# A change to a kernel

A Trainium2 kernel in Tile. Each change is traced through the code before it is run; then its result is given, and at the end why.

## The inputs

From the reference program:

~~~python
kernel_name = 'mk_conv_preact_d4_conv_nchw256_f1c7cb'
~~~

The reference program's inputs, by name, type and shape:

~~~text
x: float32 [4, 256, 56, 56]
L0_conv_reduce_w: float32 [64, 256]
L0_conv_reduce_b: float32 [64]
L0_conv_span_w: float32 [784, 64]
L0_conv_span_b: float32 [784]
L1_conv_w1: float32 [256, 256, 3, 3]
L1_conv_g1: float32 [256]
L1_conv_b1: float32 [256]
L1_conv_rm1: float32 [256]
L1_conv_rv1: float32 [256]
L1_conv_w2: float32 [256, 256, 3, 3]
L1_conv_g2: float32 [256]
L1_conv_b2: float32 [256]
L1_conv_rm2: float32 [256]
L1_conv_rv2: float32 [256]
L2_conv_w1: float32 [64, 256]
L2_conv_bn1_gamma: float32 [64]
L2_conv_bn1_beta: float32 [64]
L2_conv_bn1_mean: float32 [64]
L2_conv_bn1_var: float32 [64]
L2_conv_w2: float32 [784, 64]
L2_conv_b2: float32 [784]
L2_conv_bn2_gamma: float32 [256]
L2_conv_bn2_beta: float32 [256]
L2_conv_bn2_mean: float32 [256]
L2_conv_bn2_var: float32 [256]
L3_conv_W: float32 [256, 256]
L3_conv_b: float32 [256]
~~~

## The kernel

This version passes the check below. Parts that the changes do not touch are left out, as marked.

~~~python
from contextlib import ExitStack
import numpy as np
import concourse.bass as bass
import concourse.tile as tile
from concourse import mybir
from concourse._compat import with_exitstack
from concourse.masks import make_identity
F32 = mybir.dt.float32
AF = mybir.ActivationFunctionType
ALU = mybir.AluOpType
PSUM = bass.MemoryType.PSUM
DRAM = bass.MemoryType.DRAM
P = 128
B, C, H, W = 4, 256, 56, 56
NB = C // P
HW = H * W
PAD = 3
HP, WP = H + 2 * PAD, W + 2 * PAD
R = 64
G, GC = 16, 16
GB = P // GC
KK = 7
CR = 8
NCHUNK = H // CR
GN_EPS = 1e-5
BN_EPS = 1e-5
TY, TX = 3, 8
QY, QX = TY + KK - 1, TX + KK - 1
Q = QY * QX
NTY, NTX = -(-H // TY), W // TX
NT = NTY * NTX
TP = TY * TX
NSB = 7
HS = NSB * QY
ZF = (TY - 1) * QX + TX - 1
ZN = ZF + Q
PB = 3
ROWS_H = 9
NH = -(-H // ROWS_H)
O_PARTS = ((4, (0, 5), 5, 30), (2, (10,), 9, 26))
NXW = 3
WT, WPOS = W // 4, 6
CV_ROWS = 20
C1_ROWS = [(0, 20), (20, 38), (38, 56)]
C2_ROWS = [(0, 16), (16, 36), (36, 56)]
ST_ROWS = 4
(L1_G1, L1_B1, L1_M1, L1_V1, L1_G2, L1_B2, L1_M2, L1_V2, L2_G, L2_B, L2_M, L2_V, L3_B) = range(13)
(L0_RB, L2_G1, L2_B1, L2_M1, L2_V1) = range(5)
def run(g):
    for _ in g:
        pass
# ... lines 52 to 71 left out
):
    nc = tc.nc
    const = ctx.enter_context(tc.tile_pool(name="const", bufs=1))
    small = ctx.enter_context(tc.tile_pool(name="small", bufs=3))
    dram = ctx.enter_context(tc.tile_pool(name="dram", bufs=1, space=DRAM))
    arena = ctx.enter_context(tc.tile_pool(name="arena", bufs=1))
    def new_block():
        return arena.tile([P, HW], F32, name="xs", bufs=3)
    def new_h():
        return arena.tile([P, NT * TP], F32, name="hp")
    xv = x.rearrange("b (cb p) h w -> b cb p (h w)", p=P)
    ov = out.rearrange("b (cb p) h w -> b cb p (h w)", p=P)
    def stage(n):
        return [
            [dram.tile([P, HW], F32, name=f"x{n}_{b}_{cb}") for cb in range(NB)] for b in range(B)
        ]
    src = [[[xv[b, cb] for cb in range(NB)] for b in range(B)], stage(1), stage(2), stage(3)]
    z2_dram = dram.tile([P, G // 2, ZN], F32, name="z2_dram")
    zb2_dram = dram.tile([Q, G, TP], F32, name="zb2_dram")
    m_dram = [[dram.tile([NCHUNK, CR * W], F32, name=f"m{b}_{cb}") for cb in range(NB)] for b in range(B)]
    sf_dram = [dram.tile([NCHUNK, CR * W], F32, name=f"sf{b}") for b in range(B)]
    gavg_sb = const.tile([P, P], F32, name="gavg_sb")
    nc.scalar.dma_start(gavg_sb, gavg)
    ident_sb = const.tile([P, P], F32, name="ident_sb")
    make_identity(nc, ident_sb)
    cp = const.tile([P, NB, 13], F32, name="cp")
    nc.scalar.dma_start(cp, cpar.rearrange("(cb p) n -> p cb n", p=P))
    rp = const.tile([P, 5], F32, name="rp")
    for i in range(2):
        nc.scalar.dma_start(rp[i * R : (i + 1) * R, :], rpar)
    mhalf = const.tile([P, NB], F32, name="mhalf")
    nc.gpsimd.memset(mhalf, -0.5)
    def rsqrt_eps(dst, s, eps):
        nc.vector.tensor_scalar_add(dst, s, eps)
        nc.gpsimd.tensor_tensor(dst, dst, mhalf[:, : dst.shape[1]], ALU.pow)
    def by_channel(i):
        return cp[:, :, i]
    def by_row(i):
        return rp[:, i : i + 1]
    bn = {}
    def batch_norms():
        folds = (
            ("1", by_channel, L1_G1, L1_B1, L1_M1, L1_V1, NB),
            ("2", by_channel, L1_G2, L1_B2, L1_M2, L1_V2, NB),
            ("4", by_channel, L2_G, L2_B, L2_M, L2_V, NB),
            ("3", by_row, L2_G1, L2_B1, L2_M1, L2_V1, 1),
        )
        for name, par, _, _, _, var, n in folds:
            bn["s" + name] = const.tile([P, n], F32, name=f"bn{name}_s")
            bn["t" + name] = const.tile([P, n], F32, name=f"bn{name}_t")
            rsqrt_eps(bn["s" + name], par(var), BN_EPS)
        yield
        par_of = bn["par"] = {}
        for n in (2, 4):
            par_of[n] = const.tile([P, n], F32, name=f"par{n}_sb")
            nc.vector.tensor_reduce(
                par_of[n],
                ident_sb.rearrange("p (a e i) -> p e a i", e=n, i=GC),
                mybir.AxisListType.XY,
                ALU.add,
            )
            yield
        for i in range(3):
            for name, par, gamma, beta, mean, _, _ in folds:
                s, t = bn["s" + name], bn["t" + name]
                if i == 0:
                    nc.vector.tensor_mul(s, s, par(gamma))
                elif i == 1:
                    nc.vector.tensor_mul(t, par(mean), s)
                else:
                    nc.vector.tensor_sub(t, par(beta), t)
            yield
        s4 = bn["s4"]
        bn["s4"] = {}
        for n in (2, 4):
            bn["s4"][n] = const.tile([P, n, NB], F32, name=f"s4_{n}")
            for i in range(n):
                nc.vector.tensor_scalar_mul(bn["s4"][n][:, i, :], s4, par_of[n][:, i : i + 1])
            yield
    norm_sb = const.tile([P, 4, B, 2, NB], F32, name="norm_sb")
    norms = [[[norm_sb[:, i, b, k, :] for k in range(2)] for b in range(B)] for i in range(4)]
    def new_sums(n, pool, bufs=2):
        return pool.tile([P, n, 6], F32, name="st", bufs=bufs)
    def norm_steps(st, one_bank, layer, b, cb):
        rstd, shift = (t[:, cb : cb + 1] for t in norms[layer][b])
        mv = small.tile([P, 2], F32, name="mv")
        nc.vector.bn_aggr(mv, st)
        yield
        ps = one_bank()
        nc.tensor.matmul(ps[:, 0:1], gavg_sb, mv[:, 0:1], start=True, stop=True)
        yield
        gm = small.tile([P, 1], F32, name="gm")
        nc.vector.tensor_copy(gm, ps[:, 0:1])
        d = small.tile([P, 1], F32, name="d")
        nc.vector.tensor_sub(d, mv[:, 0:1], gm)
        nc.vector.tensor_mul(d, d, d)
        nc.vector.tensor_add(d, d, mv[:, 1:2])
        yield
        ps = one_bank()
        nc.tensor.matmul(ps[:, 0:1], gavg_sb, d, start=True, stop=True)
        yield
        rsqrt_eps(rstd, ps[:, 0:1], GN_EPS)
        yield
        nc.vector.scalar_tensor_tensor(shift, gm, -1.0, rstd, ALU.mult, ALU.mult)
        yield
    def mark():
        return len(nc.cur_bb.bb.instructions)
    def in_order(since):
        last = {}
        for i in nc.cur_bb.bb.instructions[since:]:
            if i.engine in last:
                tc.add_manual_dep(
                    i,
                    last[i.engine].name,
                    mybir.DependencyInfo(mybir.DependencyClass.NoSync, mybir.DependencyReason.DATA),
                    reason="program order",
                )
            last[i.engine] = i
    def field(t):
        return t[:, ZF : ZF + KK * QX].rearrange("p (y x) -> p y x", x=QX)[:, :, :KK]
    def load_block(dst, block, parts=(NCHUNK,)):
        j = 0
        for n in parts:
            at = slice(j * CR * W, (j + n) * CR * W)
            nc.sync.dma_start(dst[:, at], block[:, at])
            j += n
    def involution_layer(layer, xin, xout, red, span, sb, xs_of, ahead=None, pending=None):
        with ExitStack() as es:
            wpool = es.enter_context(tc.tile_pool(name="iw", bufs=1))
            big = es.enter_context(tc.tile_pool(name="ibig", bufs=1))
            work = es.enter_context(tc.tile_pool(name="iwork", bufs=2))
            banks = es.enter_context(tc.tile_pool(name="banks", bufs=4, space=PSUM))
            def two_banks():
                return banks.tile([P, 2, 512], F32, name="ps")
            def one_bank():
                return two_banks()[:, 0, :]
            def warm(n, by):
                ps = one_bank()
                for _ in range(n):
                    nc.tensor.matmul(ps[:, :P], ident_sb, by, start=True, stop=True)
            def load(b, cb, parts=(NCHUNK,)):
                xs_of[b, cb] = new_block()
                load_block(xs_of[b, cb], xin[b][cb], parts)
            since = mark()
            if layer == 0:
                load(0, 0, (4, 3))
                load(0, 1, (2, 2, 2, 1))
                nc.scalar.copy(norm_sb[:, 3, B - 1, 1, :], mhalf)
            red_sb = wpool.tile([P, NB, 2, R], F32, name="red_sb")
            def load_red():
                for i in range(2):
                    eng = nc.gpsimd if layer == 0 else nc.scalar
                    eng.dma_start(red_sb[:, :, i], red.rearrange("(cb p) r -> p cb r", p=P))
            if layer == 2:
                load_red()
            z_sb = wpool.tile([P, G // 2, ZN], F32, name="z_sb")
            zb_sb = wpool.tile([Q, G, TP], F32, name="zb_sb")
            def make_tables(z_sb, zb_sb, span, sb, scratch, eng, parts):
                n = NB * KK * KK * GB
                taps = scratch[:, :n].rearrange("p (cb k g) -> p cb k g", cb=NB, g=GB)
                for i in range(2):
                    for cb in range(NB):
                        eng.dma_start(taps[i * R : (i + 1) * R, cb], span[cb * R : (cb + 1) * R])
                bias_g = scratch[:, n : n + KK * KK].rearrange("p (y x) -> p y x", y=KK)
                bias_f = scratch[:, n + KK * KK : n + KK * KK + ZN]
                nc.gpsimd.memset(z_sb, 0.0)
                nc.gpsimd.memset(bias_f, 0.0)
                for i in range(2):
                    eng.dma_start(
                        bias_g[i * R : i * R + G].rearrange("g y x -> g (y x)"),
                        sb.rearrange("(g i) k -> g i k", i=GC)[:, 0, :],
                    )
                yield
                for i in range(2):
                    half = slice(i * R, (i + 1) * R)
                    for cb in range(NB):
                        m = GB // 2
                        for gp in range(m):
                            nc.scalar.copy(
                                field(z_sb[half, cb * m + gp, :]),
                                taps[half, cb, :, 2 * gp + i].rearrange("p (y x) -> p y x", x=KK),
                            )
                            yield
                for i in range(2):
                    half = slice(i * R, i * R + G)
                    nc.scalar.copy(field(bias_f[half]), bias_g[half])
                yield
                n = TP // parts
                zb = zb_sb.rearrange("q g (k i) -> q i k g", i=2)
                for p0 in range(0, TP, n):
                    pair = two_banks()
                    for p in range(p0, p0 + n):
                        k, i = divmod(p - p0, 2)
                        half = slice(i * R, i * R + G)
                        z0 = ZF - p // TX * QX - p % TX
                        nc.tensor.matmul(
                            pair[:Q, i, k * G : (k + 1) * G],
                            bias_f[half, z0 : z0 + Q],
                            ident_sb[half, half],
                            start=True,
                            stop=True,
                        )
                    nc.scalar.copy(
                        zb[:, :, p0 // 2 : (p0 + n) // 2],
                        pair[:Q, :, : n // 2 * G].rearrange("q i (k g) -> q i k g", g=G),
                    )
                    yield
            def sums(b, cb):
                st = new_sums(NCHUNK, work, 3)
                sums_of[b, cb] = st
                for j in range(NCHUNK):
                    nc.vector.bn_stats(st[:, j, :], xs_of[b, cb][:, j * CR * W : (j + 1) * CR * W])
                    yield
            sums_of = {}
# ... lines 286 to 288 left out
            strip_sb = wpool.tile([P, HS, QX], F32, name="strip_sb")
# ... lines 290 to 310 left out
            def window(ty):
                k, j = divmod(ty, TY)
                return (0, NSB, 2 * NSB - 1)[j] + k
            def next_windows():
# ... lines 315 to 317 left out
                xw = work.tile([Q, NTY, P], F32, name="xw", bufs=NXW)
# ... lines 319 to 331 left out
            def bottleneck(b):
                rstd, shift = norms[layer][b]
                redn = work.tile([P, NB, 2, R], F32, name="redn", bufs=1)
# ... lines 335 to 349 left out
                hb = small.tile([P, 1], F32, name="hb")
# ... lines 351 to 357 left out
                for j in range(0, NH, 2):
# ... lines 359 to 375 left out
                    for i, m in enumerate(halves):
                        rows = min(ROWS_H, H - (j + i) * ROWS_H)
                        a0, n = (j + i) * ROWS_H // TY, -(-rows // TY)
                        for py in range(min(rows, TY)):
                            dst = hp[m, py, :, a0 : a0 + n, :]
                            if layer == 0:
                                nc.scalar.activation(dst, s[m, py, :, :n, :], AF.Identity, bias=hb[m])
                            else:
                                nc.scalar.activation(
                                    dst, s[m, py, :, :n, :], AF.Relu, bias=hb[m], scale=bn["s3"][m]
                                )
                        if len(halves) > 1:
# ... lines 388 to 390 left out
            def begin():
                steps = lambda g, n: [next(g) for _ in range(n)]
                tables = make_tables(z_sb, zb_sb, span, sb, new_block(), nc.gpsimd, 1)
                next(tables)
                load_red()
                hp = new_h().rearrange("p (y x a t) -> p y x a t", y=TY, x=TX, t=NTX)
                nc.gpsimd.memset(strip_sb, 0.0)
                nc.gpsimd.memset(hp[:, TY - 1, :, NTY - 1, :], 0.0)
                h_of[0] = hp
                folds = batch_norms()
                sums0, sums1 = sums(0, 0), sums(0, 1)
                redn = work.tile([P, NB, 2, R], F32, name="redn", bufs=1)
                rstd, shift = norms[0][0]
                next(folds)
                steps(tables, 17)
                warm(8, xs_of[0, 0][:, :P])
                steps(sums0, NCHUNK)
                norm = norm_of(0, 0, 0, sums_of[0, 0])
                steps(norm, 2)
                next(folds)
                steps(norm, 1)
                warm(2, ident_sb)
                steps(norm, 1)
                steps(folds, 2)
                steps(norm, 1)
                steps(sums1, 2)
                steps(norm, 1)
                nc.vector.tensor_scalar_mul(redn[:, 0], red_sb[:, 0], rstd[:, 0:1])
                steps(sums1, NCHUNK - 2)
                next(tables)
                warm(8, ident_sb)
                pairs = [two_banks() for _ in range(4)]
                bank = pairs[3][:, 1, :]
                norm = norm_steps(sums_of[0, 1], lambda: bank, 0, 0, 1)
                def products(j, ci):
                    y0 = j * ROWS_H
                    rows = min(ROWS_H, H - y0)
                    nc.tensor.matmul(
                        pairs[j // 2][:, j % 2, : rows * W],
                        redn[:, ci].rearrange("p i r -> p (i r)"),
                        xs_of[0, ci][:, y0 * W : (y0 + rows) * W],
                        start=(ci == 0),
                        stop=(ci == NB - 1),
                    )
                for j in range(NH):
                    products(j, 0)
                steps(norm, 2)
                next(folds)
                steps(norm, 2)
                next(folds)
                steps(norm, 2)
                nc.vector.tensor_scalar_mul(redn[:, 1], red_sb[:, 1], rstd[:, 1:2])
                for ci in range(NB):
                    nc.tensor.matmul(
                        bank[:, 1:2],
                        red_sb[:, ci].rearrange("p i r -> p (i r)"),
# ... lines 447 to 450 left out
                hb = small.tile([P, 1], F32, name="hb")
                nc.vector.tensor_add(hb, bank[:, 1:2], by_row(L0_RB))
                for j in range(NH):
                    products(j, 1)
                    rows = min(ROWS_H, H - j * ROWS_H)
                    a0, n = j * ROWS_H // TY, -(-rows // TY)
                    s = pairs[j // 2][:, j % 2, : ROWS_H * W].rearrange("p (a y t x) -> p y x a t", y=TY, t=NTX, x=TX)
                    for py in range(min(rows, TY)):
                        dst = hp[:, py, :, a0 : a0 + n, :]
                        if (j + py) % 2 == 0:
                            nc.scalar.activation(dst, s[:, py, :, :n, :], AF.Identity, bias=hb)
                        else:
                            nc.vector.tensor_scalar_add(dst, s[:, py, :, :n, :], hb)
                return folds
            def tap_matrices(b, cb, hooks):
                hp = h_of[b]
                kt = big.tile([Q, GB, TP // PB, NT, PB], F32, name="kt")
                for n in range(GB // 2 * TP // PB):
                    gp, pb = divmod(n, TP // PB)
                    ps = two_banks()
                    for k in range(PB):
                        py, px = divmod(pb * PB + k, TX)
                        z0 = ZF - py * QX - px
                        for i in range(2):
                            nc.tensor.matmul(
                                ps[:Q, i, k * NT : (k + 1) * NT],
                                z_sb[i * R : (i + 1) * R, cb * GB // 2 + gp, z0 : z0 + Q],
                                hp[i * R : (i + 1) * R, py, px].rearrange("p a t -> p (a t)"),
                                start=True,
                                stop=True,
                            )
                    g0, p0 = 2 * gp, pb * PB
                    if n % 4 == 1:
                        for i in range(2):
                            for k in range(PB):
                                nc.scalar.activation(
                                    kt[:, g0 + i, pb, :, k],
                                    ps[:Q, i, k * NT : (k + 1) * NT],
                                    AF.Identity,
                                    bias=zb_sb[:, cb * GB + g0 + i, p0 + k : p0 + k + 1],
                                )
                    else:
                        nc.vector.tensor_tensor(
                            kt[:, g0 : g0 + 2, pb],
                            ps[:Q, :, : PB * NT].rearrange("q i (k t) -> q i t k", k=PB),
                            zb_sb[:, cb * GB + g0 : cb * GB + g0 + 2, p0 : p0 + PB]
                            .unsqueeze(2)
                            .to_broadcast([Q, 2, NT, PB]),
                            ALU.add,
                        )
                    for h in hooks.get(n, ()):
                        h()
                return kt
            def apply(b, cb, kt, tx, xw):
                img = xs_of[b, cb].rearrange("p (h w) -> p h w", w=W)
                y0 = 0
                for ng, tys, nty, rows in O_PARTS:
# ... lines 508 to 523 left out
                    un = work.tile([P, 2, O_PARTS[0][3] // 2 * TX], F32, name="un")
# ... lines 525 to 542 left out
            if layer == 2:
                sin_sb = wpool.tile([H, H], F32, name="sin_sb")
                nc.sync.dma_start(sin_sb, cs[:, H:])
                cs2_sb = wpool.tile([P, W], F32, name="cs2_sb")
                nc.sync.dma_start(cs2_sb, cs2)
                cmean = wpool.tile([P, 32], F32, name="cmean")
                nc.gpsimd.memset(cmean, 1.0 / C)
                one = wpool.tile([P, 1], F32, name="one")
                nc.gpsimd.memset(one, 1.0)
                m2_of = [wpool.tile([H, W], F32, name=f"m2_{cb}") for cb in range(NB)]
                half = wpool.tile([P, H], F32, name="half")
                nc.gpsimd.memset(half, 0.0)
                first_of, cf_of = {}, {}
            def gx_tile():
                return work.tile([P, CR * W], F32, name="gx", bufs=3)
            def dead(b, cb, at, n):
                if b < B - 1:
                    return xs_of[b, cb][:, at : at + n]
                if None not in xs_of:
                    xs_of[None] = new_block()
                return xs_of[None][:, at : at + n]
            def channel_mean(b, cb):
                xs = xs_of[b, cb]
                rstd, shift = norms[3][b]
                if cb == 0:
                    first_of[b] = small.tile([P, NB], F32, name="first")
# ... lines 569 to 577 left out
                for k, t in enumerate((rstd, shift)):
                    c = small.tile([P, 32], F32, name=f"mean{k}", bufs=1)
# ... lines 580 to 592 left out
                add = small.tile([P, 1], F32, name="add")
# ... lines 594 to 603 left out
            def gate_factors(b):
# ... lines 605 to 607 left out
                cf = small.tile([P, NB], F32, name="cf")
# ... lines 609 to 642 left out
                scale = small.tile([P, NB], F32, name="gscale")
                bias = small.tile([P, NB], F32, name="gbias")
# ... lines 645 to 649 left out
                sf = small.tile([H, W], F32, name="sf", bufs=1)
# ... lines 651 to 654 left out
            def gate_chunk(b, j, cb):
                rstd, shift = norms[3][b]
                at = slice(j * CR * W, (j + 1) * CR * W)
                if cb == 0:
                    sf_of[b] = work.tile([P, CR * W], F32, name="sfb", bufs=2)
# ... lines 660 to 664 left out
                xn = work.tile([P, CR * W], F32, name="gn", bufs=1)
# ... lines 666 to 675 left out
            def last_ones():
                by = ident_sb[:, : CR * CR]
                for i, axes in enumerate(("p (j r) -> p r j", "p (j r) -> p j r")):
                    last_xn[i] = dead(B - 1, NB - 1, 6 * CR * W + 128 + i * CR, CR)
                    nc.vector.tensor_reduce(last_xn[i], by.rearrange(axes, r=CR), mybir.AxisListType.X, ALU.add)
# ... lines 681 to 733 left out
            def last_gates(b):
                rstd, shift = norms[3][b]
                inv = small.tile([P, 1], F32, name="inv", bufs=1)
                nc.vector.reciprocal(inv, rstd[:, 1:2])
                cfx = small.tile([P, 1], F32, name="cfx", bufs=1)
                nc.vector.tensor_add(cfx, cf_of[b][:, 1:2], inv)
                back = small.tile([P, 1], F32, name="back", bufs=1)
                nc.vector.scalar_tensor_tensor(back, shift[:, 1:2], -1.0, inv, ALU.mult, ALU.mult)
                ps = one_bank()
                nc.tensor.matmul(ps[:H, :W], half, cs2_sb, start=True, stop=True)
                rows = dead(b, NB - 1, 0, CR * W)[:H]
                nc.vector.tensor_tensor(
                    rows.rearrange("y (r w) -> y r w", r=CR),
                    ps[:H, :W].unsqueeze(1).to_broadcast([H, CR, W]),
                    last_xn[0][:H].unsqueeze(2).to_broadcast([H, CR, W]),
                    ALU.mult,
                )
                for j in range(NCHUNK):
                    at = slice(j * CR * W, (j + 1) * CR * W)
                    sf = one_bank()[:, : CR * W]
                    nc.tensor.matmul(sf, last_xn[1][:H, j : j + 1].to_broadcast([H, P]), rows, start=True, stop=True)
                    for cb in range(NB):
                        xs, xn = xs_of[b, cb][:, at], last_xn[j, cb]
                        f = cfx if cb == 1 else cf_of[b][:, cb : cb + 1]
                        nc.vector.scalar_tensor_tensor(xn, sf, f, xn, ALU.add, ALU.mult)
                        if cb == 0:
                            nc.gpsimd.tensor_tensor(xs, xs, xn, ALU.add)
                            nc.gpsimd.dma_start(ov[b, cb][:, at], xs)
                        else:
                            nc.scalar.activation(xs, xn, AF.Identity, bias=back)
                            nc.sync.dma_start(ov[b, cb][:, at], xs)
            def step(g):
                return lambda: next(g, None)
            def place(hooks, g, at):
                for n in at:
                    hooks.setdefault(n, []).append(step(g))
            def norm_of(layer, b, cb, st):
                return norm_steps(st, one_bank, layer, b, cb)
            hooks0 = {}
            if layer == 0:
                place(hooks0, begin(), (2, 5))
            else:
                since = mark()
                nc.sync.dma_start(z_sb, z2_dram)
                nc.sync.dma_start(zb_sb, zb2_dram)
                run(bottleneck(0))
                hooks0[3] = list(pending[0])
            next_strip()
            for i in range(NXW):
                hooks0.setdefault(2 + 5 * i, []).extend((next_windows, next_strip))
            def last_column(sums):
                return lambda: sums(NTX - 1)
            def load_step(b, cb):
                return lambda: load(b, cb)
            chunks, begun = [], [0, 0]
            def advance(i):
                def go():
                    if begun[i] < len(chunks):
                        next(chunks[begun[i]], None)
                        begun[i] += 1
                return go
            next_load, next_gate = (advance(i) for i in range(2))
            def tables2():
                scratch = room["rows"] = new_block()
                n0 = NB * KK * KK * GB + KK * KK + ZN
                z2 = scratch[:, n0 : n0 + G // 2 * ZN].rearrange("p (g z) -> p g z", g=G // 2)
                n0 += G // 2 * ZN
                zb2 = scratch[:Q, n0 : n0 + G * TP].rearrange("p (g t) -> p g t", g=G)
                yield from make_tables(z2, zb2, span2, sb2, scratch, nc.sync, 6)
                nc.sync.dma_start(z2_dram, z2)
                nc.sync.dma_start(zb2_dram, zb2)
                yield
            prev = None
            for u, (b, cb) in enumerate(units):
                hooks = hooks0 if u == 0 else {}
                if prev is not None:
                    pb, pc, st, last_sums = prev
                    hooks.setdefault(1, []).append(last_column(last_sums))
                    place(hooks, norm_of(layer + 1, pb, pc, st), (2, 6, 7, 11, 12, 13))
                    if layer == 2 and u < 3:
                        g = norm_of(2, B - 1, u - 1, pending[1][u - 1])
# ... lines 815 to 826 left out
                if b + 1 < B:
                    n = 16 if layer == 0 else (26, 21)[cb]
                    hooks.setdefault(n, []).append(load_step(b + 1, cb))
                if layer == 0 and cb == 1 and b + 1 < B:
                    place(hooks, norm_of(0, b + 1, 0, sums_of[b + 1, 0]), (15, 19, 20, 24, 25, 26))
                last_image = layer == 0 and b == B - 1
                if last_image and cb == 0:
                    g2 = tables2()
                    place(hooks, g2, (16,))
                elif last_image:
                    place(hooks, g2, (3, 6, 10, 14, 18, 22, 23))
                    hooks.setdefault(28, []).append(ahead[0])
                kt = tap_matrices(b, cb, hooks)
                early = [[] for _ in range(NTX)]
                late = [[] for _ in range(NTX)]
# ... lines 842 to 850 left out
                            def norm_last():
                                yield from norm_of(0, b + 1, 1, sums_of[b + 1, 1])
# ... lines 853 to 879 left out
                st = small.tile([P, NTX, 6], F32, name="st_last", bufs=1) if last else new_sums(NTX, work, 3)
                img = xs_of[b, cb].rearrange("p (h w) -> p h w", w=W)
                def column_sums(tx, st=st, img=img):
                    nc.vector.bn_stats(st[:, tx, :], img[:, :, tx * TX : (tx + 1) * TX])
# ... lines 884 to 898 left out
            if layer == 2:
# ... lines 900 to 909 left out
                for _ in range(2):
                    next(normed)
                next(factors)
                run(normed)
                for _ in range(2):
                    next(factors)
                last_gates(b)
            in_order(since)
            return st
    room = {}
    def load_rows(i, xin):
        y0, y1 = C1_ROWS[i % 3]
        lo, hi = max(0, y0 - 1), min(H, y1 + 1)
        n = (CV_ROWS + 2) * W
        for ci in range(NB):
            dst = room["rows"][:, ci * n : ci * n + (hi - lo) * W]
            nc.sync.dma_start(dst, xin[i // 3][ci][:, lo * W : hi * W])
    def raw_weights(ci, part, parts, eng):
        n = 9 * C // parts
        t = room["h" if ci == 0 else "v2"]
        w = wc1[ci * P : (ci + 1) * P].rearrange("c k n -> c (k n)")
        eng.dma_start(t[:, part * n : (part + 1) * n], w[:, part * n : (part + 1) * n])
    def begin_conv():
        room["v2"] = new_block()
        load_rows(0, src[1])
        raw_weights(1, 0, 1, nc.sync)
    def begin_weights(part):
        if part == 0:
            room["h"] = new_h()
        raw_weights(0, part, 3, nc.scalar)
    def conv_layer(xin, xout, st, ahead):
        with ExitStack() as es:
            wpool = es.enter_context(tc.tile_pool(name="cw", bufs=1))
            work = es.enter_context(tc.tile_pool(name="cwork", bufs=2))
            mm_ps = es.enter_context(tc.tile_pool(name="cmm_ps", bufs=8, space=PSUM))
            def one_bank():
                return mm_ps.tile([P, 512], F32, name="mm")
            tt, stt = nc.vector.tensor_tensor, nc.vector.scalar_tensor_tensor
            KS, K2 = (1, 2, 3, 4, 0, 5), (1, 2, 3)
            u1_sb = wpool.tile([P, NB, 3, WPOS, C], F32, name="u1_sb")
            ux_sb = wpool.tile([P, NB, len(K2), C], F32, name="ux_sb")
            u2_sb = wpool.tile([P, NB, 3, WPOS, C], F32, name="u2_sb")
            room["xr"] = new_block()
            NY, NX = NB * CV_ROWS * WT, CV_ROWS * W
            n_xr = [0]
            def new_xr():
                n_xr[0] += 1
                at = (n_xr[0] - 1) % 2 * NX
                return room["xr"][:, at : at + NX]
            last_y = wpool.tile([P, NY], F32, name="last_y")
            def y_tile(k):
                if k < 5:
                    return room["h"][:, k * NY : (k + 1) * NY]
                return room["xr"][:, 2 * NX : 2 * NX + NY] if k == 5 else last_y
            n_v2, n_h = [0], [0]
            def new_v2():
                n_v2[0] += 1
                at = (n_v2[0] - 1) % 5 * NY
                return room["v2"][:, at : at + NY]
            def new_half():
                n_h[0] += 1
                return room["v2" if n_h[0] % 2 else "xr"][:, 5 * NY : 5 * NY + NY // 2]
            def row_weights(u, wc, raw=None):
                ws = []
                for ci in range(NB):
                    w = wc[ci * P : (ci + 1) * P].rearrange("c (y x) n -> c y x n", y=3)
                    nc.sync.dma_start(u[:, ci, :, 0, :], w[:, :, 0, :])
                    nc.sync.dma_start(u[:, ci, :, 5, :], w[:, :, 2, :])
                    us = [u[:, ci, :, k, :] for k in range(WPOS)]
                    if raw is None:
                        w1 = new_xr()[:, : 3 * C].rearrange("p (y n) -> p y n", y=3)
                        nc.scalar.dma_start(w1, w[:, :, 1, :])
                        ws.append((us[0], w1, us[5], *us[1:5]))
                    else:
                        r = raw[ci][:, : 9 * C].rearrange("p (y x n) -> p x y n", y=3, x=3)
                        ws.append((r[:, 0], r[:, 1], r[:, 2], *us[1:5]))
                yield
                for w0, w1, w2, u1, u2, u3, u4 in ws:
                    tt(u2, w0, w2, ALU.add)
                    tt(u1, u2, w1, ALU.add)
                    tt(u2, u2, w1, ALU.subtract)
                    yield
                for w0, w1, w2, u1, u2, u3, u4 in ws:
                    stt(u4, w2, 4.0, w0, ALU.mult, ALU.add)
                    stt(u3, w1, 2.0, u4, ALU.mult, ALU.add)
                    stt(u4, w1, -2.0, u4, ALU.mult, ALU.add)
                    yield
            def column_weights(ci, k0, k1):
                w0, w1, w2 = (u1_sb[:, ci, y, k0:k1, :] for y in range(3))
                x = ux_sb[:, ci, k0 - 1 : k1 - 1, :]
                s = new_v2()[:, : (k1 - k0) * C].rearrange("p (k n) -> p k n", n=C)
                tt(s, w0, w2, ALU.add)
                tt(x, s, w1, ALU.subtract)
                tt(w1, s, w1, ALU.add)
            ph1 = wpool.tile([P, 4, CV_ROWS + 2, NB, WT + 1], F32, name="ph1")
            nc.gpsimd.memset(ph1[:, 0, :, :, 0:1], 0.0)
            nc.gpsimd.memset(ph1[:, 1, :, :, WT : WT + 1], 0.0)
            ph2 = wpool.tile([P, 4, H + 2, NB, WT + 1], F32, name="ph2")
# ... lines 1008 to 1013 left out
            def scales(b):
                shift_of[b] = small.tile([P, NB], F32, name="shift2")
                nc.vector.tensor_add(shift_of[b], norms[1][b][1], bn["t2"])
            s1_6, s2_6 = (wpool.tile([P, NB], F32, name=f"s{k}_6") for k in (1, 2))
# ... lines 1018 to 1021 left out
            def rows1(i):
                y0, y1 = C1_ROWS[i % 3]
                return y0, y1, max(0, y0 - 1), min(H, y1 + 1)
            def load_residual(i, co):
                y0, y1 = C2_ROWS[i % 3]
                xr = new_xr()
                xr_of[i, co] = xr
                nc.sync.dma_start(xr[:, : (y1 - y0) * W], xin[i // 3][co][:, y0 * W : y1 * W])
            def phases(i):
                y0, y1, lo, hi = rows1(i)
                n, r0 = y1 - y0 + 2, lo - (y0 - 1)
                rstd, shift = norms[1][i // 3]
                if y0 == 0:
                    nc.vector.memset(ph1[:, :, 0], 0.0)
                if y1 == H:
                    nc.vector.memset(ph1[:, :, n - 1], 0.0)
                for ci in range(NB):
                    at = ci * (CV_ROWS + 2) * W
                    xr = room["rows"][:, at : at + (hi - lo) * W].rearrange("p (r t j) -> p j r t", t=WT, j=4)
                    for j in range(4):
                        q, t0 = (j + 1) % 4, (j + 1) // 4
                        dst = ph1[:, q, r0 : r0 + hi - lo, ci, t0 : t0 + WT]
                        s, t = rstd[:, ci : ci + 1], shift[:, ci : ci + 1]
                        nc.scalar.activation(dst, xr[:, j], AF.Identity, bias=t, scale=s)
                        yield
# ... lines 1047 to 1074 left out
            def new_v(key):
                v_of[key] = work.tile([P, WPOS, (CV_ROWS + 2) * NB, WT], F32, name="v")
                return v_of[key]
            def input1(i):
                y0, y1, _, _ = rows1(i)
                n = y1 - y0 + 2
                yield from transform(new_v((1, i)), ph1[:, :, :n], n)
            def input2(i):
                y0, y1 = C2_ROWS[i % 3]
                yield from transform(new_v((2, i)), ph2[:, :, y0 : y1 + 2], y1 - y0 + 2)
            def columns(i, k, half):
                y0, y1, _, _ = rows1(i)
                m = (y1 - y0) // 2
                v = v_of[1, i][:, k].rearrange("p (r e c) t -> p e r (c t)", e=2, c=NB)
                d = [v[:, 0, :m], v[:, 1, :m], v[:, 0, 1 : m + 1], v[:, 1, 1 : m + 1]]
                t = v2_of[i, k, half] = new_v2().rearrange("p (e r n) -> p e r n", e=2, n=NB * WT)
                pairs = ((1, 2, ALU.add), (2, 1, ALU.subtract)), ((0, 2, ALU.subtract), (1, 3, ALU.subtract))
                for e, (p, q, op) in enumerate(pairs[half]):
                    tt(t[:, e, :m], d[p], d[q], op)
            FIRST = [(K2[0], 0), (K2[0], 1), (K2[1], 0), (K2[1], 1), (K2[2], 0)]
            def run_all(items):
                while items:
                    items.pop(0)()
# ... lines 1098 to 1102 left out
                def y(name):
                    if name not in y_of:
                        t = {1: 0, 2: 1, 3: 2, "a": 3, "ya": 4, "yd": 5, "b": 6}[name]
                        y_of[name] = y_tile(t)[:, : NB * n * WT]
                    return y_of[name]
# ... lines 1108 to 1195 left out
            def conv2(i, after, sums, tail):
# ... lines 1197 to 1203 left out
                def part(k, co):
                    if k not in tiles:
                        tiles[k] = y_tile({"q": 1, "p": 0, "t": 3, "r": 2, "ya": 4, "yd": 5}[k])
                    return tiles[k][:, co * m : (co + 1) * m]
                for co in range(NB):
                    x = xr_of[i, co][:, : n * W]
                    res = work.tile([P, CV_ROWS * W], F32, name="res", bufs=1)[:, : n * W]
# ... lines 1211 to 1214 left out
                    def residual(y, j, rj=rj, co=co):
                        s2 = s2_6 if j in (1, 2) else bn["s2"]
                        y = y.rearrange("p (r t) -> p r t", t=WT)
                        stt(rj[:, j], y, s2[:, co : co + 1], rj[:, j], ALU.mult, ALU.add)
# ... lines 1219 to 1262 left out
                    def stats(ks, x=x, co=co):
                        for k in ks:
                            at = (k * ST_ROWS - y0) * W
                            nc.vector.bn_stats(sums[co][:, k, :], x[:, at : at + ST_ROWS * W])
# ... lines 1267 to 1273 left out
            def step(g):
                return lambda: next(g, None)
            def place(after, g, at):
                for k in at:
                    after[k].append(step(g))
# ... lines 1279 to 1283 left out
            since = mark()
            weights1, weights2 = row_weights(u1_sb, wc1, (room["h"], room["v2"])), row_weights(u2_sb, wc2)
            next(weights1)
            ps = one_bank()
            for _ in range(28):
                nc.tensor.matmul(ps[:, :P], ident_sb, ident_sb, start=True, stop=True)
            for _ in range(NB):
                next(weights1)
            run(phases(0))
            load_rows(1, xin)
            g = input1(0)
            for _ in range(4):
                next(g)
            run(weights1)
            run(g)
            scales(0)
            tail1, tail2, slow = [], [], [norm_steps(st, one_bank, 1, B - 1, NB - 1)]
            for s, (conv, i) in enumerate(order):
                after = [[] for _ in range(12)]
# ... lines 1303 to 1328 left out
                else:
                    if i % 3 == 0:
                        sums_of[i // 3] = [
                            new_sums(H // ST_ROWS, work, 4)
                            if i // 3 < B - 1
                            else small.tile([P, H // ST_ROWS, 6], F32, name=f"st_c{co}", bufs=1)
# ... lines 1335 to 1361 left out
    ahead = [begin_conv] + [lambda part=part: begin_weights(part) for part in range(3)]
    st = involution_layer(0, src[0], src[1], red0, span0, sb0, {}, ahead)
    blocks = {}
    def begin_last():
        for cb in range(NB):
            blocks[0, cb] = new_block()
            load_block(blocks[0, cb], src[2][0][cb])
    pending = conv_layer(src[1], src[2], st, begin_last)
    involution_layer(2, src[2], src[3], red2, span2, sb2, blocks, pending=pending)
def _layout(inputs):
    f = {k: np.asarray(v) for k, v in inputs.items()}
    def span(w):
        w = w.reshape(NB, GB, KK * KK, R).transpose(0, 3, 2, 1)
        return w.reshape(NB * R, KK * KK, GB)
    def span_bias(b):
        return np.repeat(b.reshape(G, KK * KK), GC, axis=0)
    def conv(w):
        return w.transpose(1, 2, 3, 0).reshape(C, 9, C)
# ... lines 1380 to 1408 left out
def kernel(**inputs):
# ... lines 1410 to 1413 left out
    for name, a in _layout(inputs).items():
        arrays[f"in_{name}_dram"] = a
        args.append(
            nc.dram_tensor(f"in_{name}_dram", a.shape, mybir.dt.from_np(a.dtype), kind="ExternalInput").ap()
        )
    args.append(nc.dram_tensor("out_0_dram", (B, C, H, W), F32, kind="ExternalOutput").ap())
# ... lines 1420 to 1424 left out
~~~

## The check

Each version is built for the chip and then run in the instruction-level simulator with its race detector on. The run must end, and the outputs must be finite and agree with the reference within bounds. A version can fail by a data race, a semaphore race, a deadlock, NaN or inf, wrong values, a read of memory that it has not written, or a refusal by the build. The simulator fills memory that was never written with NaN and refuses most reads of bytes that still belong to an earlier tile. Tile gives a tile its slot at its first write; tiles of one tag take their slots in the order in which the code first writes them, while other ready work may be reordered; a deadlock over slots is found when the kernel is built.

## Change 1, to the kernel above

~~~diff
--- before.py
+++ after.py
@@ -187,6 +187,35 @@
                     reason="program order",
                 )
             last[i.engine] = i
+    def bias_table(bias, sb, load, copy):
+        bias_g = bias[:, : KK * KK].rearrange("p (y x) -> p y x", y=KK)
+        bias_f = bias[:, KK * KK : KK * KK + ZN]
+        for i in range(2):
+            load(
+                bias_g[i * R : i * R + G].rearrange("g y x -> g (y x)"),
+                sb.rearrange("(g i) k -> g i k", i=GC)[:, 0, :],
+            )
+        nc.gpsimd.memset(bias_f, 0.0)
+        yield
+        for i in range(2):
+            half = slice(i * R, i * R + G)
+            copy(field(bias_f[half]), bias_g[half])
+        yield
+    def window_biases(zb_sb, bias, ps):
+        bias_f = bias[:, KK * KK : KK * KK + ZN]
+        for p in range(TP):
+            half = slice(p % 2 * R, p % 2 * R + G)
+            z0 = ZF - p // TX * QX - p % TX
+            nc.tensor.matmul(
+                ps[:Q, p * G : (p + 1) * G],
+                bias_f[half, z0 : z0 + Q],
+                ident_sb[half, half],
+                start=True,
+                stop=True,
+            )
+        nc.scalar.copy(
+            zb_sb.rearrange("q g p -> q p g"), ps[:Q, : TP * G].rearrange("q (p g) -> q p g", g=G)
+        )
     def field(t):
         return t[:, ZF : ZF + KK * QX].rearrange("p (y x) -> p y x", x=QX)[:, :, :KK]
     def load_block(dst, block, parts=(NCHUNK,)):
@@ -195,6 +224,7 @@
             at = slice(j * CR * W, (j + n) * CR * W)
             nc.sync.dma_start(dst[:, at], block[:, at])
             j += n
+    room = {}
     def involution_layer(layer, xin, xout, red, span, sb, xs_of, ahead=None, pending=None):
         with ExitStack() as es:
             wpool = es.enter_context(tc.tile_pool(name="iw", bufs=1))
@@ -214,7 +244,7 @@
                 load_block(xs_of[b, cb], xin[b][cb], parts)
             since = mark()
             if layer == 0:
-                load(0, 0, (4, 3))
+                load(0, 0, (2, 2, 2, 1))
                 load(0, 1, (2, 2, 2, 1))
                 nc.scalar.copy(norm_sb[:, 3, B - 1, 1, :], mhalf)
             red_sb = wpool.tile([P, NB, 2, R], F32, name="red_sb")
@@ -226,56 +256,23 @@
                 load_red()
             z_sb = wpool.tile([P, G // 2, ZN], F32, name="z_sb")
             zb_sb = wpool.tile([Q, G, TP], F32, name="zb_sb")
-            def make_tables(z_sb, zb_sb, span, sb, scratch, eng, parts):
-                n = NB * KK * KK * GB
-                taps = scratch[:, :n].rearrange("p (cb k g) -> p cb k g", cb=NB, g=GB)
+            def span_table(z_sb, span, scratch, load, copy):
+                taps = scratch[:, : NB * KK * KK * GB].rearrange("p (cb k g) -> p cb k g", cb=NB, g=GB)
                 for i in range(2):
                     for cb in range(NB):
-                        eng.dma_start(taps[i * R : (i + 1) * R, cb], span[cb * R : (cb + 1) * R])
-                bias_g = scratch[:, n : n + KK * KK].rearrange("p (y x) -> p y x", y=KK)
-                bias_f = scratch[:, n + KK * KK : n + KK * KK + ZN]
+                        load(taps[i * R : (i + 1) * R, cb], span[cb * R : (cb + 1) * R])
                 nc.gpsimd.memset(z_sb, 0.0)
-                nc.gpsimd.memset(bias_f, 0.0)
-                for i in range(2):
-                    eng.dma_start(
-                        bias_g[i * R : i * R + G].rearrange("g y x -> g (y x)"),
-                        sb.rearrange("(g i) k -> g i k", i=GC)[:, 0, :],
-                    )
                 yield
                 for i in range(2):
                     half = slice(i * R, (i + 1) * R)
                     for cb in range(NB):
                         m = GB // 2
                         for gp in range(m):
-                            nc.scalar.copy(
+                            copy(
                                 field(z_sb[half, cb * m + gp, :]),
                                 taps[half, cb, :, 2 * gp + i].rearrange("p (y x) -> p y x", x=KK),
                             )
                             yield
-                for i in range(2):
-                    half = slice(i * R, i * R + G)
-                    nc.scalar.copy(field(bias_f[half]), bias_g[half])
-                yield
-                n = TP // parts
-                zb = zb_sb.rearrange("q g (k i) -> q i k g", i=2)
-                for p0 in range(0, TP, n):
-                    pair = two_banks()
-                    for p in range(p0, p0 + n):
-                        k, i = divmod(p - p0, 2)
-                        half = slice(i * R, i * R + G)
-                        z0 = ZF - p // TX * QX - p % TX
-                        nc.tensor.matmul(
-                            pair[:Q, i, k * G : (k + 1) * G],
-                            bias_f[half, z0 : z0 + Q],
-                            ident_sb[half, half],
-                            start=True,
-                            stop=True,
-                        )
-                    nc.scalar.copy(
-                        zb[:, :, p0 // 2 : (p0 + n) // 2],
-                        pair[:Q, :, : n // 2 * G].rearrange("q i (k g) -> q i k g", g=G),
-                    )
-                    yield
             def sums(b, cb):
                 st = new_sums(NCHUNK, work, 3)
                 sums_of[b, cb] = st
@@ -390,35 +387,37 @@
                     yield
             def begin():
                 steps = lambda g, n: [next(g) for _ in range(n)]
-                tables = make_tables(z_sb, zb_sb, span, sb, new_block(), nc.gpsimd, 1)
+                scratch = new_block()
+                n = NB * KK * KK * GB
+                biases = bias_table(scratch[:, n:], sb, nc.gpsimd.dma_start, nc.scalar.copy)
+                tables = span_table(z_sb, span, scratch, nc.gpsimd.dma_start, nc.scalar.copy)
+                next(biases)
                 next(tables)
                 load_red()
                 hp = new_h().rearrange("p (y x a t) -> p y x a t", y=TY, x=TX, t=NTX)
                 nc.gpsimd.memset(strip_sb, 0.0)
                 nc.gpsimd.memset(hp[:, TY - 1, :, NTY - 1, :], 0.0)
                 h_of[0] = hp
+                next(biases)
+                run(tables)
+                window_biases(zb_sb, scratch[:, n:], one_bank())
                 folds = batch_norms()
                 sums0, sums1 = sums(0, 0), sums(0, 1)
                 redn = work.tile([P, NB, 2, R], F32, name="redn", bufs=1)
                 rstd, shift = norms[0][0]
-                next(folds)
-                steps(tables, 17)
-                warm(8, xs_of[0, 0][:, :P])
                 steps(sums0, NCHUNK)
                 norm = norm_of(0, 0, 0, sums_of[0, 0])
                 steps(norm, 2)
-                next(folds)
-                steps(norm, 1)
-                warm(2, ident_sb)
-                steps(norm, 1)
-                steps(folds, 2)
+                warm(4, ident_sb)
+                steps(norm, 2)
+                warm(8, ident_sb)
                 steps(norm, 1)
                 steps(sums1, 2)
                 steps(norm, 1)
                 nc.vector.tensor_scalar_mul(redn[:, 0], red_sb[:, 0], rstd[:, 0:1])
-                steps(sums1, NCHUNK - 2)
-                next(tables)
-                warm(8, ident_sb)
+                steps(sums1, 2)
+                next(folds)
+                steps(sums1, NCHUNK - 4)
                 pairs = [two_banks() for _ in range(4)]
                 bank = pairs[3][:, 1, :]
                 norm = norm_steps(sums_of[0, 1], lambda: bank, 0, 0, 1)
@@ -432,12 +431,15 @@
                         start=(ci == 0),
                         stop=(ci == NB - 1),
                     )
-                for j in range(NH):
+                for j in range(4):
                     products(j, 0)
                 steps(norm, 2)
                 next(folds)
+                products(4, 0)
                 steps(norm, 2)
                 next(folds)
+                products(5, 0)
+                products(6, 0)
                 steps(norm, 2)
                 nc.vector.tensor_scalar_mul(redn[:, 1], red_sb[:, 1], rstd[:, 1:2])
                 for ci in range(NB):
@@ -452,15 +454,13 @@
                 nc.vector.tensor_add(hb, bank[:, 1:2], by_row(L0_RB))
                 for j in range(NH):
                     products(j, 1)
+                for j in range(NH):
                     rows = min(ROWS_H, H - j * ROWS_H)
                     a0, n = j * ROWS_H // TY, -(-rows // TY)
                     s = pairs[j // 2][:, j % 2, : ROWS_H * W].rearrange("p (a y t x) -> p y x a t", y=TY, t=NTX, x=TX)
                     for py in range(min(rows, TY)):
                         dst = hp[:, py, :, a0 : a0 + n, :]
-                        if (j + py) % 2 == 0:
-                            nc.scalar.activation(dst, s[:, py, :, :n, :], AF.Identity, bias=hb)
-                        else:
-                            nc.vector.tensor_scalar_add(dst, s[:, py, :, :n, :], hb)
+                        nc.scalar.activation(dst, s[:, py, :, :n, :], AF.Identity, bias=hb)
                 return folds
             def tap_matrices(b, cb, hooks):
                 hp = h_of[b]
@@ -771,7 +771,7 @@
                 return norm_steps(st, one_bank, layer, b, cb)
             hooks0 = {}
             if layer == 0:
-                place(hooks0, begin(), (2, 5))
+                place(hooks0, begin(), (1, 2, 4, 6, 7))
             else:
                 since = mark()
                 nc.sync.dma_start(z_sb, z2_dram)
@@ -795,13 +795,14 @@
             next_load, next_gate = (advance(i) for i in range(2))
             def tables2():
                 scratch = room["rows"] = new_block()
-                n0 = NB * KK * KK * GB + KK * KK + ZN
-                z2 = scratch[:, n0 : n0 + G // 2 * ZN].rearrange("p (g z) -> p g z", g=G // 2)
-                n0 += G // 2 * ZN
-                zb2 = scratch[:Q, n0 : n0 + G * TP].rearrange("p (g t) -> p g t", g=G)
-                yield from make_tables(z2, zb2, span2, sb2, scratch, nc.sync, 6)
+                n = NB * KK * KK * GB
+                z2 = scratch[:, n : n + G // 2 * ZN].rearrange("p (g z) -> p g z", g=G // 2)
+                room["bias"] = scratch[:, NB * (CV_ROWS + 2) * W :]
+                biases = bias_table(room["bias"], sb2, nc.sync.dma_start, nc.gpsimd.tensor_copy)
+                next(biases)
+                yield from span_table(z2, span2, scratch, nc.sync.dma_start, nc.gpsimd.tensor_copy)
+                next(biases)
                 nc.sync.dma_start(z2_dram, z2)
-                nc.sync.dma_start(zb2_dram, zb2)
                 yield
             prev = None
             for u, (b, cb) in enumerate(units):
@@ -834,8 +835,8 @@
                     g2 = tables2()
                     place(hooks, g2, (16,))
                 elif last_image:
-                    place(hooks, g2, (3, 6, 10, 14, 18, 22, 23))
-                    hooks.setdefault(28, []).append(ahead[0])
+                    place(hooks, g2, (1,))
+                    hooks.setdefault(16, []).append(ahead[0])
                 kt = tap_matrices(b, cb, hooks)
                 early = [[] for _ in range(NTX)]
                 late = [[] for _ in range(NTX)]
@@ -916,7 +917,6 @@
                 last_gates(b)
             in_order(since)
             return st
-    room = {}
     def load_rows(i, xin):
         y0, y1 = C1_ROWS[i % 3]
         lo, hi = max(0, y0 - 1), min(H, y1 + 1)
@@ -1284,12 +1284,12 @@
             since = mark()
             weights1, weights2 = row_weights(u1_sb, wc1, (room["h"], room["v2"])), row_weights(u2_sb, wc2)
             next(weights1)
-            ps = one_bank()
-            for _ in range(28):
-                nc.tensor.matmul(ps[:, :P], ident_sb, ident_sb, start=True, stop=True)
             for _ in range(NB):
                 next(weights1)
             run(phases(0))
+            zb2 = room["bias"][:Q, KK * KK + ZN : KK * KK + ZN + G * TP].rearrange("p (g t) -> p g t", g=G)
+            window_biases(zb2, room["bias"], one_bank())
+            nc.sync.dma_start(zb2_dram, zb2)
             load_rows(1, xin)
             g = input1(0)
             for _ in range(4):
~~~

### Trace

1. Hunks in order.
- New `bias_table`: two DMAs into `bias_g` (columns 0..48 of `bias`), memset of `bias_f` (columns 49..209), two `field` copies.
- New `window_biases`: 24 matmuls into one PSUM AP `ps`, then one ScalarE copy into `zb_sb`.
- `room = {}` moves up.
- `load(0, 0, ...)` is split (2,2,2,1); 7 chunks as before.
- `make_tables` becomes `span_table`; the bias part and its `two_banks()` pair, indexed `pair[:Q, i, ...]`, go.
- `begin`: new scratch layout, `window_biases(..., one_bank())`, reordered `folds`, `norm`, `warm`, `products`; evacuation all on ScalarE.
- `place(hooks0, begin(), (1, 2, 4, 6, 7))`.
- `tables2`: `z2` offset, `room["bias"]`, GpSimd copies, `zb2_dram` store removed.
- `g2` placed at (1,), `ahead[0]` at 16.
- `conv_layer`: 28 warm matmuls go; `window_biases` on an `mm` bank and the `zb2_dram` store are added.

2. Constants. QY=9, QX=14, Q=126, TP=24, ZF=2·14+7=35, ZN=161, G=16, R=64, n=2·49·8=784. In `begin`, `bias` is scratch columns 784 on: `bias_g` 784..832, `bias_f` 833..993, inside HW=3136. Taps hold 0..783, so no overlap. `field` takes 35..132 of 161.

3. Are the operands of `window_biases` written and legal? The memset covers `bias_f` on all 128 partitions. `bias_g` is written on partitions 0..15 and 64..79 and copied from the same. z0 runs from 35 (p=0) through 20 (p=9) to 0 (p=23); z0+126 ≤ 161. The output spans 24·16=384 fp32 columns, under 512. lhsT is [16,126] and rhs [16,16], both SBUF with the same start partition. The final copy pairs `ps` column p·16+g with `zb_sb[q,g,p]`, which is the right mapping. This check closes.

4. Which bank does each matmul write?
- Old code: `k, i = divmod(p - p0, 2)`, `half = slice(i * R, ...)`, output `pair[:Q, i, k * G : (k + 1) * G]`. Operands from partition 0 wrote bank 0 of the pair, and operands from partition 64 wrote bank 1.
- New code: `half = slice(p % 2 * R, p % 2 * R + G)`, output `ps[:Q, p * G : (p + 1) * G]`, with `ps = two_banks()[:, 0, :]`, one 2 KiB bank.
- p=0: operands at partitions 0..15, columns 0..15, output partitions 0..125.
- p=1: operands at 64..79, columns 16..31, same output partitions.
- p=12: partitions 0..15, columns 192..207.
- p=23: partitions 64..79, columns 368..383.

The Trainium skill, "TensorE: Matmul & The Clock Gate", states that the row of a matmul's tile position comes from where lhsT and rhs start in SBUF, and that small-K matmuls in distinct row groups run concurrently, starting a few ns apart. So p and p+1 sit in row tiles 0 and 64 and overlap in time.

The Trainium skill, "PSUM — Partial Sum Buffer", states that different row tiles may not access one bank at the same time and that software must synchronise them. It reports the collision error at 4 or more fp32 columns per matmul; here there are 16.

5. Does anything order p against p+1? Both write quadrants 0..3 of the same bank, at disjoint columns, so neither reads the other's data. Tile gives two TensorE instructions queue order only, which does not suffice across row tiles. The closing `in_order(since)` adds `DependencyClass.NoSync` edges, which fix issue order and add no wait. Matmuls complete in program order, but that does not stop them overlapping. No instruction stands between them in the loop. The conflict arises at p=0 and p=1, early in layer 0, and again in `conv_layer` on an `mm` bank. `tap_matrices` keeps the split, `ps[:Q, i, ...]` with `z_sb[i * R : ...]`, one bank per row tile; the change drops it only here.

6. Written-bits. Every matmul has `start=True, stop=True`; it clears bits, not data, and nothing accumulates. Earlier columns survive for the copy.

7. Generator counts. `batch_norms` yields 1+2+3+2=8 times, and the code after the eighth yield is empty.
- Old: the printed `next(folds)` and `steps(folds, 2)` give 1+1+2+1+1=6, plus 2 hooks = 8.
- New: 1+1+1=3, plus 5 hooks = 8, provided the omitted lines 447 to 450 advance nothing; the old count agrees with that.
- `sums1`: 2+2+3=7. First `norm`: 2+2+1+1=6, matching six yields; `rstd` is written at step 5, before `redn[:, 0]`. Second `norm`: 6.
- `products(j, 0)` covers j=0..6, and NH=7.
- Layer 0 uses no `bn` entries in the printed lines.

8. PSUM slots and accumulation in `begin`. Tag `ps` has 4 slots. The bias bank, the norm banks and the warm banks are each read or finished before the four `pairs` are first written, so the slots free up. `products` use pairs[0..2] in both banks and pairs[3] bank 0; `bank` is pairs[3] bank 1. The norm's `start=True` matmuls therefore clear no product group's bits. Moving the evacuation after all `products(j, 1)` only reads later.

9. `tables2` progress. It now yields 1+16+1=18 times. The hook at 16 (cb 0) takes one step and the hook at 1 (cb 1) one more; the old printed placements gave 8 steps against 25 yields. The remaining steps, if any, are in left-out lines (842 to 879), so whether `z2_dram` is stored before `ahead[0]` at hook 16 is not shown. If it is not, `load_rows(0)` writes columns from 0 up to 21·56=1176, and from 1232, over taps and `z2` (784..2071). That would be a later fault, in the last image of layer 0.

10. `room["bias"]` starts at 2·22·56=2464. `load_rows` reaches at most 1232+22·56=2464, so it stays clear. `bias_g` is 2464..2512, `bias_f` 2513..2673, `zb2` offset 210..593, that is 2674..3057, under 3136. `z2` ends at 784+8·161=2072. The GpSimd copies are SBUF to SBUF, starting at partitions 0 and 64, which is legal. `zb2` is written whole by the copy before its store, and layer 2 loads `zb2_dram` afterwards.

11. Removed warm matmuls fed no reader, and no wait goes with them. `room` is defined before its first use. No new pool tags are added, so space is unchanged. The arena tag `xs` gets the same three early blocks.

12. Weighing. The fault of steps 4 and 5 rests on printed lines, is present in every schedule, and comes at the start of layer 0, ahead of the open question in step 9. The forecast is a PSUM bank conflict between the row-tile-0 and row-tile-64 matmuls in `window_biases`, reported as a data race.

Verdict before the run: it fails with a data race (chance of passing: 10 in 100).

### Result

The version failed with a data race.

~~~text
PsumBankConflict: PSUM bank conflict (core 0): PE WRITE(ps_178) and the earlier PE WRITE(ps_178) both use PSUM bank 0, partitions 0-31, and nothing orders them: the earlier instruction is PE instruction #1 and engine PE is only synchronized with PE instructions through #0. PSUM collision: two Tensor Engine matmuls from different row tiles (stationary operands at SBUF partitions 0 and 64, tiling mode 32x128) write the same PSUM bank quadrant (partitions 0-125 and 0-125) without ordering. The PE array runs different row tiles of one tiling mode concurrently; on trn2 this is NRT error 1004 (PSUM_COLLISION) at 4 or more fp32 columns per matmul and silently wrong sums at 1-2 columns.
Prior Instruction I-179 :  PE Matmult wait:S[Activation_49]>=2 out=[dt.float32@ps_178_set:[[1024, 126], [1, 16]]] in=[dt.float32@ident_sb_106_set:[[128, 16], [1, 16]], dt.float32@xs_146_set+868:[[3136, 16], [1, 126]]] start_tensor_calc=True stop_tensor_calc=True tile_size=(32, 128) tile_position=(0, 0) 
Current Instruction I-180 :  PE Matmult wait:S[Activation_49]>=3 out=[dt.float32@ps_178_set+16:[[1024, 126], [1, 16]]] in=[dt.float32@ident_sb_106_set+8256:[[128, 16], [1, 16]], dt.float32@xs_146_set+201571:[[3136, 16], [1, 126]]] start_tensor_calc=True stop_tensor_calc=True tile_size=(32, 128) tile_position=(64, 0) 
~~~

## Trying a fix

Steps 4 and 5 found it: I-179 is p=0 (stationary partition 0), I-180 is p=1 (partition 64, output +16), unordered in ps_178. `half = slice(p % 2 * R, ...)` must name one row tile; both halves hold equal biases, and this mends both callers while keeping one bank and one copy.

~~~diff
--- before.py
+++ after.py
@@ -205,5 +205,5 @@
         bias_f = bias[:, KK * KK : KK * KK + ZN]
         for p in range(TP):
-            half = slice(p % 2 * R, p % 2 * R + G)
+            half = slice(0, G)
             z0 = ZF - p // TX * QX - p % TX
             nc.tensor.matmul(
~~~

All 24 matmuls now start at SBUF partition 0, so queue order suffices within the bank, in `begin` and in `conv_layer`. The biases and the 16 by 16 identity keep their values; slots and space are unchanged. What the first fault may have hidden remains: the GpSimd copies over GpSimd memsets in `tables2`, and left-out lines that likely advance `g2` seventeen times, which the old 25 yields need and the new 18 would fit. These weigh little. Chance of passing: 85 in 100.

The patched version passed the check.

The pass confirms that with `half = slice(0, G)` the one bank serves both callers; the patched version was not run on a chip. The patch cures the fault: no second row tile writes there. It gives up the overlap of row tiles 0 and 64 and leaves the biases at partitions 64..79 loaded and copied but unread, so those lines in `bias_table` could go. The count of seventeen for `g2` was a guess at left-out lines.

## Why change 1 failed

The rule comes from the Trainium skill, "PSUM — Partial Sum Buffer": different row tiles of one tiling mode may not write one bank quadrant without synchronisation, even at disjoint columns. Before the change the row tiles alternated too, but `pair[:Q, i, k * G : (k + 1) * G]` gave each its own bank. A chip would be harmed as well: each of these matmuls is wide enough for the collision error that the page reports.

The trace in hindsight. Steps 4 and 5 decided it and hold. Step 1 calls the scratch layout of `begin` new, but its bias columns are those of the old code: 784..832 and 833..993.

Steps 7 and 9 rested in part on left-out lines. The patched version keeps the `folds` hooks, `g2` at (1,) and `ahead[0]` at 16. Its pass shows that step 9's possible overwrite of `z2` by `load_rows(0)` does not spoil the result in the simulator. The GpSimd copies to partitions 64 and up, called legal in step 10, are kept in the patched version and passed the check with it.

To carry over. When a change merges matmul outputs from several PSUM banks into one, list the start partition of each matmul's SBUF operands. If two matmuls of one tiling mode start in different row tiles and write the same quadrant of one bank with nothing but queue order between them, they need separate banks or quadrants, a wait or an explicit drain between them, or operands moved to one row tile, even when their columns are disjoint.
